# A change to a kernel

A Trainium2 kernel in raw Bass. Each change is traced through the code before it is run; then its result is given, and at the end why.

## The reference

~~~python
import numpy as np
import jax
import jax.numpy as jnp
def _softmax(x, axis=-1):
    return jax.nn.softmax(x, axis=axis)
def _gelu(x):
    return jax.nn.gelu(x, approximate=True)
def _silu(x):
    return jax.nn.silu(x)
def _sigmoid(x):
    return jax.nn.sigmoid(x)
def _layernorm(x, axis=-1, eps=1e-05):
    m = jnp.mean(x, axis=axis, keepdims=True)
    v = jnp.var(x, axis=axis, keepdims=True)
    return (x - m) / jnp.sqrt(v + eps)
def _scatter_add(tgt, idx, src, axis=0):
    return tgt.at[idx].add(src)
def _segment_sum(src, seg, n):
    return jax.ops.segment_sum(src, seg, n)
kernel_name = 'mk_adj_preln_d1_adj_r2_eeea70'
def setup_inputs(seed: int=0):
    np.random.seed(seed)
    _w = jnp.asarray
    def _rec_inputs():
        import jax
        import jax.numpy as jnp
        _gk = jax.random.key(seed)
        x = -0.0005207 + 1.001 * jax.random.normal(jax.random.fold_in(_gk, 1), (4096, 128), jnp.float32)
        _a = jax.random.bernoulli(jax.random.fold_in(_gk, 2), 0.00195312, (4096, 4096))
        adj = _a.astype(jnp.int32)
        return (x, adj)
    x, adj = _rec_inputs()
    def _L0_gnn_setup():
        import jax, jax.numpy as jnp
        import numpy as np
        ALPHA = 0.2
        MASK_VAL = -9000000000000000.0
        key = jax.random.key(seed)
        k1, k2, k3, k4 = jax.random.split(key, 4)
        N, Fin, Fout = (4096, 128, 128)
        h = jax.random.normal(k1, (N, Fin), dtype=jnp.float32)
        adj = jax.random.randint(k2, (N, N), 0, 2, dtype=jnp.int32)
        W = jax.random.normal(k3, (Fin, Fout), dtype=jnp.float32) * 0.06
        a = jax.random.normal(k4, (2 * Fout, 1), dtype=jnp.float32) * 0.06
        return {'h': h, 'adj': adj, 'W': W, 'a': a}
    _L0_gnn_all = _L0_gnn_setup()
    _L0_gnn_in = {k: v for k, v in _L0_gnn_all.items() if k in ('W', 'a')}
    del _L0_gnn_all
    return {'x': x, 'adj': adj, 'L0_gnn_W': _L0_gnn_in['W'], 'L0_gnn_a': _L0_gnn_in['a']}
def reference(x, adj, L0_gnn_W, L0_gnn_a):
    import jax
    import jax.numpy as jnp
    def _L0_gnn_ref(h, adj, W, a):
        import jax, jax.numpy as jnp
        import numpy as np
        ALPHA = 0.2
        MASK_VAL = -9000000000000000.0
        Fout = W.shape[1]
        Wh = h @ W
        a1, a2 = (a[:Fout, 0], a[Fout:, 0])
        e = (Wh @ a1)[:, None] + (Wh @ a2)[None, :]
        e = jnp.where(e > 0, e, ALPHA * e)
        e = jnp.where(adj > 0, e, MASK_VAL)
        attention = jax.nn.softmax(e, axis=1)
        h_prime = attention @ Wh
        return jax.nn.elu(h_prime)
    h = jnp.maximum(_layernorm(x, axis=-1), 0.0)
    x = x + _L0_gnn_ref(h, adj, L0_gnn_W, L0_gnn_a)
    return x
_drawn_inputs = setup_inputs
def setup_inputs(seed=0):
    import zlib
    import numpy as np
    out = dict(_drawn_inputs(seed))
    spreads = {}
    factors = {}
    for name, (base, spread) in spreads.items():
        noise = np.random.default_rng([zlib.crc32(name.encode()), seed]).standard_normal(out[name].shape)
        drawn = base * np.exp(spread * noise) if base else spread * noise
        out[name] = jnp.asarray(drawn.astype(out[name].dtype))
    for name, factor in factors.items():
        out[name] = (out[name] * factor).astype(out[name].dtype)
    return out
~~~

## The kernel

This version passes the check below. Parts that the changes do not touch are left out, as marked.

~~~python
from contextlib import ExitStack
import math
import concourse.bass as bass
from concourse import mybir
ALU = mybir.AluOpType
ACT = mybir.ActivationFunctionType
AX = mybir.AxisListType
F32 = mybir.dt.float32
F16 = mybir.dt.float16
BF16 = mybir.dt.bfloat16
I32 = mybir.dt.int32
U32 = mybir.dt.uint32
U8 = mybir.dt.uint8
P = 128
BT = 4
BLOCK = BT * P
CT = 2 * BT
CHUNK = CT * P
EPS = 1e-5
ALPHA = 0.2
B = 1.0 - ALPHA
LOG_WEIGHT = 7.5 * math.log(2.0)
LOG_VALUE = 10.0 * math.log(2.0)
SEED = 2.0 ** -50
WEIGHT_RANGE = (0.6, 60000.0)
VALUE_SQUARES = 60000.0 ** 2
VALUE_RMS = 4.0
MASKED = 9e15
RING = 4
WORDS = 4
PT = 3
def bass_graph_attention(nc: bass.Bass, x: bass.AP, adj: bass.AP, w: bass.AP, a: bass.AP, out: bass.AP):
    N, F = x.shape
    T = N // P
    NB = N // BLOCK
    G = NB // 2
    C = N // CHUNK
    U = NB
    V = F + 1
    W2 = F + 2
    VP = 160
    LO, HI = 0, 1
    BANKS = ((0, 3), (3, 6), (6, 8))
    assert F == P and w.shape == (F, F) and N == 4096
    x_v = x.rearrange("(b p q) f -> b p q f", p=P, q=BT)
    out_v = out.rearrange("(c b p q) f -> c p b q f", b=2, p=P, q=BT)
    adj_v = adj.rearrange("(c b p q) (u j) -> c b u p q j", b=2, p=P, q=BT, j=BLOCK)
    adj_rows_v = adj.rearrange("(b p q) j -> b p q j", p=P, q=BT)
    out_rows_v = out.rearrange("(b p q) f -> b p q f", p=P, q=BT)
    with ExitStack() as ctx:
        def sb(name, shape, dt):
            return ctx.enter_context(nc.sbuf_tensor(name, shape, dt))
        def ps(name, shape, dt):
            return ctx.enter_context(nc.psum_tensor(name, shape, dt))
        def sem(name):
            return ctx.enter_context(nc.semaphore(name))
        x_sb = sb("x_sb", [P, T, F], F32)
        raw = sb("raw", [P, RING, CT, BLOCK], I32)
        mask = sb("mask", [P, RING, CT, BLOCK], U8)
        words = sb("words", [P, WORDS, CHUNK], F32)
        g_row = sb("g_row", [P, N], F32)
        val = sb("val", [P, T, 2, VP], F16)
        wh_sb = sb("wh_sb", [P, T, W2], F32)
        h_t = sb("h_t", [P, 4, BLOCK], F32)
        hn = sb("hn", [P, 2, BT, F], F32)
        v32 = sb("v32", [P, 2, CT, F], F32)
        num = sb("num", [P, CT, V], F32)
        hp = sb("hp", [P, CT, F], F32)
        neg = sb("neg", [P, CT, F], F32)
# ... lines 70 to 77 left out
        step_bias = sb("step_bias", [P, 1], F32)
# ... lines 79 to 88 left out
        gq_word = sb("gq_word", [P, 2, T], F32)
# ... lines 90 to 109 left out
        mask_t = ps("mask_t", [P, 2, 2, 512], F32)
        aux = acc[:, 3, :]
        words_h = words[:].bitcast(F16).rearrange("p s (i e) -> p s i e", e=2)
        gq_word_h = gq_word[:].bitcast(F16).rearrange("p u (t e) -> p u t e", e=2)
        mask_pairs = mask[:].bitcast(BF16).rearrange("p s t (j h) -> p s t j h", h=2)
        maskt_pairs = mask_t[:].bitcast(BF16)
        maskt_bytes = mask_t[:].bitcast(U8).rearrange("p s h (i e) -> p s h i e", e=2)
        def acc_tile(t):
            return acc[:, t // PT, (t % PT) * V:(t % PT + 1) * V]
        def acc_bank(k):
            t0, t1 = BANKS[k]
            return acc[:, k, 0:(t1 - t0) * V].rearrange("p (t v) -> p t v", v=V)
        def projected(bank, n):
            return bank[:, 0:n * W2].rearrange("p (t f) -> p t f", f=W2)
        def group(g):
            return slice(g * CT, (g + 1) * CT)
        def turned_bank(b):
            return mask_t[:, 1, b % 2, :]
        x_in = [sem(f"x_in{b}") for b in range(NB)]
        w_in = sem("w_in")
        raw_in = [[sem(f"raw_in{s}_{k}") for k in range(2)] for s in range(RING)]
        first_bytes = sem("first_bytes")
        act_bytes = sem("act_bytes")
        turned = sem("turned")
        words_ready = sem("words_ready")
        words_free = sem("words_free")
# ... lines 136 to 151 left out
        ht_ps = sem("ht_ps")
# ... lines 153 to 156 left out
        word_ready = sem("word_ready")
# ... lines 158 to 161 left out
        vl_ready = sem("vl_ready")
        z_ready = sem("z_ready")
        spread_ps = sem("spread_ps")
        grow_ready = sem("grow_ready")
        wh_sum = sem("wh_sum")
        mean_ps = sem("mean_ps")
# ... lines 168 to 173 left out
        sum_ready = sem("sum_ready")
        res_ready = sem("res_ready")
        less_one = sem("less_one")
# ... lines 177 to 179 left out
        last_res = sem("last_res")
        out_done = sem("out_done")
# ... lines 182 to 198 left out
        gen_res = sem("gen_res")
        gen_out = sem("gen_out")
        GEN_STEPS = 10
        OUT_DMAS = C - 1 + 4
        block = ctx.enter_context(nc.Block())
        def wait_bank(engine, c, k):
            if k < 2:
                engine.wait_ge(acc_done, 2 * c + k + 1)
            else:
                engine.wait_ge(words_free, U * BT * (c + 1))
        @block.sync
        def _(sp):
            def load_x(b):
                sp.dma_start(x_sb[:, b * BT:(b + 1) * BT, :], x_v[b]).then_inc(x_in[b], 16)
            def load_raw(n, k):
                sp.dma_start(raw[:, n % RING, k * BT:(k + 1) * BT], adj_v[n // U, k, n % U]).then_inc(raw_in[n % RING][k], 16)
            for b in range(4):
                load_x(b)
            load_raw(0, 0)
            for b in range(4, 6):
                load_x(b)
            load_raw(0, 1)
            for b in range(6, NB):
                load_x(b)
            for n in range(1, C * U):
                for k in range(2):
                    if n == RING and k == 0:
                        sp.wait_ge(first_bytes, 1)
                    elif n >= RING:
                        sp.wait_ge(act_bytes, 2 * (n - RING) + k)
                    load_raw(n, k)
            last = x_sb[:, (C - 1) * CT:C * CT]
            sp.wait_ge(last_res, 1)
            sp.dma_start(out_v[C - 1, :, 0, 0:3], last[:, 0:3]).then_inc(out_done, 16)
            sp.wait_ge(last_res, 2)
            sp.dma_start(out_v[C - 1, :, 0, 3:4], last[:, 3:4]).then_inc(out_done, 16)
            sp.dma_start(out_v[C - 1, :, 1, 0:2], last[:, 4:6]).then_inc(out_done, 16)
            sp.wait_ge(last_res, 3)
            sp.dma_start(out_v[C - 1, :, 1, 2:4], last[:, 6:8]).then_inc(out_done, 16)
            sp.wait_ge(general_ready, 1)
            with sp.If(sp.value_load(general[0:1, 0:1], min_val=0, max_val=1) > 0):
                sp.wait_ge(out_done, 16 * OUT_DMAS)
                with sp.Fori(0, NB) as b:
                    with sp.Fori(0, BT) as q:
                        sp.wait_ge(gen_res, b * BT + q + 1)
                        sp.nop(nofuse=True)
                        sp.dma_start(adj_rows, adj_rows_v[bass.ds(b, 1), :, bass.ds(q, 1)].rearrange("g p q j -> (g p q) j")
                                     ).then_inc(gen_in, 16)
                        sp.dma_start(x_tile, x_v[bass.ds(b, 1), :, bass.ds(q, 1)].rearrange("g p q f -> (g p q) f")
                                     ).then_inc(gen_in, 16)
                        sp.wait_ge(gen_res, b * BT + q + 2)
                        sp.nop(nofuse=True)
                        sp.dma_start(out_rows_v[bass.ds(b, 1), :, bass.ds(q, 1)].rearrange("g p q f -> (g p q) f"), res_tile
                                     ).then_inc(gen_out, 16)
                        sp.wait_ge(gen_out, (b * BT + q + 1) * 16)
                        sp.nop(nofuse=True)
            sp.wait_ge(out_done, 16 * OUT_DMAS)
        @block.gpsimd
        def _(pool):
            nc.gpsimd.memset(ident[:], 0.0).then_inc(ident_ready, 1)
            pool.wait_ge(ident_ready, 1)
            nc.gpsimd.affine_select(out=ident[:], in_=ident[:], compare_op=ALU.not_equal, fill=1.0, base=0,
                                    pattern=[[-1, P]], channel_multiplier=1).then_inc(ident_ready, 1)
            pool.wait_ge(ident_ready, 2)
            nc.gpsimd.tensor_copy(ident_b[:], ident[:]).then_inc(ident_ready, 1)
            nc.gpsimd.memset(ones[:], 1.0)
            nc.gpsimd.memset(seed_row[:], SEED).then_inc(consts, 1)
            pool.sem_inc(hp_ready, 1)
            def inverse_deviation(i, t0, t1):
                pool.wait_ge(var_ready, i + 1)
                nc.gpsimd.tensor_tensor(half_rstd[:, t0:t1], var4[:, t0:t1], minus_half[:, 0:t1 - t0], ALU.pow).then_inc(rstd_ready, 1)
            def centre(b):
                pool.wait_ge(mean_in, b // 2 + 2)
                pool.wait_ge(ht_ps, b - 1)
                for q in range(2, BT):
                    t = b * BT + q
                    last = nc.gpsimd.tensor_scalar(hn[:, b % 2, q], x_sb[:, t], -2.0, twice[:, t:t + 1], ALU.mult, ALU.add)
                last.then_inc(hn_pool, 1)
# ... lines 277 to 301 left out
            for i, n in enumerate((4, 2, 1)):
                pool.wait_ge(wh_sum, G - 1 + i)
                nc.gpsimd.tensor_tensor(total[:, 0:n], total[:, 0:n], total[:, n:2 * n], ALU.add).then_inc(wh_sum, 1)
            def tail(c):
                pool.wait_ge(rz_ready, c + 1)
                nc.gpsimd.tensor_tensor(hp[:], num[:, :, 0:F], rz[:].unsqueeze(2).broadcast_to([P, CT, F]), ALU.mult
                                        ).then_inc(hp_ready, 1)
                pool.wait_ge(hp_ready, c + 2)
                pool.nop(nofuse=True)
                nc.gpsimd.tensor_scalar(neg[:], hp[:], 0.0, None, ALU.min).then_inc(neg_ready, 1)
                pool.wait_ge(pos_ready, c + 1)
                nc.gpsimd.tensor_tensor(hp[:], hp[:], x_sb[:, group(c)], ALU.add).then_inc(sum_ready, 1)
                pool.wait_ge(res_ready, c + 1)
            pool.wait_ge(squares_ready, G)
            for c in range(C - 1):
                tail(c)
            nc.gpsimd.tensor_scalar(hp[:], x_sb[:, (C - 1) * CT:C * CT], -1.0, None, ALU.add).then_inc(less_one, 1)
            pool.drain().then_inc(pool_done, 1)
        @block.scalar
        def _(act):
# ... lines 322 to 325 left out
            def centre(b):
                act.wait_ge(mean_in, b + 1 if b < 2 else b // 2 + 2)
                if b >= 2:
                    act.wait_ge(ht_ps, b - 1)
                for q in range(2) if b >= 2 else range(2, BT):
                    t = b * BT + q
                    last = nc.scalar.activation(hn[:, b % 2, q], x_sb[:, t], ACT.Identity, scale=-2.0, bias=twice[:, t:t + 1])
                last.then_inc(hn_act, 1)
            def rectify(b):
                act.wait_ge(ht_ps, b + 1)
                if b >= 4:
                    act.wait_ge(wh_ps, 3 * (b // 2 - 2) + 3)
                nc.scalar.activation(h_t[:, b % 4], turned_bank(b), ACT.Relu, scale=-1.0).then_inc(ht_ready, 1)
            def exponentials(g0, g1):
                act.wait_ge(wh_ready, 3 * g1)
                tt = slice(g0 * CT, g1 * CT)
                f1, f2 = (wh_sb[:, tt, F + u] for u in range(2))
                for row, f, scale, bias in ((gq[:, 0, tt], f1, -B, log_weight), (gq[:, 1, tt], f2, B, log_weight),
                                            (dv[:, tt], f2, ALPHA, log_value)):
                    nc.scalar.activation(row, f, ACT.Exp, scale=scale, bias=bias[:, 0:1]).then_inc(exps_ready, 1)
            def high_values(g, t0, t1):
                if g == 0:
                    act.wait_ge(v32_first, t1 // BT)
                else:
                    act.wait_ge(v32_ready, g)
                nc.scalar.copy(val[:, g * CT + t0:g * CT + t1, 0, 0:F], v32[:, g % 2, t0:t1]).then_inc(vh_ready, 1)
            def to_bytes(c, u, k):
                n = c * U + u
                act.wait_ge(raw_in[u % RING][k], (2 * c + u // RING + 1) * 16)
                if n >= RING:
                    act.wait_ge(turned, n - RING + 1)
                nc.scalar.activation(mask[:, u % RING, k * BT:(k + 1) * BT], raw[:, u % RING, k * BT:(k + 1) * BT], ACT.Sign,
                                     scale=1.0, bias=step_bias[:, 0:1]).then_inc(act_bytes, 1)
            def row_copy(g, k):
                act.wait_ge(spread_ps, 2 * g + k + 1)
                nc.scalar.copy(g_row[:, g * CHUNK + k * 512:g * CHUNK + (k + 1) * 512], mask_t[:, 0, k, :] if g == 0 else aux
                               ).then_inc(grow_ready, 1)
            def square(g):
                if g >= 1:
                    act.wait_ge(squares_ready, g)
                nc.scalar.activation(neg[:], val[:, group(g), 0, 0:F], ACT.Square, accum_out=squares[:, g:g + 1]
                                     ).then_inc(squares_ready, 1)
            centre(0)
            centre(1)
            act.wait_ge(wt_ps, 1)
            nc.scalar.copy(wa_t[:], aux[:, 0:W2]).then_inc(wt_ready, 1)
            rectify(0)
            act.wait_ge(wa_ps, 1)
# ... lines 374 to 409 left out
            for g in range(G):
                square(g)
            def tail(c):
                act.wait_ge(neg_ready, c + 1)
                nc.scalar.activation(hp[:], hp[:], ACT.Relu).then_inc(pos_ready, 1)
                nc.scalar.activation(neg[:], neg[:], ACT.Exp).then_inc(ex_ready, 1)
            def store(c):
                act.wait_ge(res_ready, c + 1)
                act.dma_start(out_v[c].rearrange("p b q f -> p b (q f)"),
                              x_sb[:, group(c)].rearrange("p (b q) f -> p b (q f)", b=2)).then_inc(out_done, 16)
            for c in range(1, C):
                for u in range(6):
                    for k in range(2):
                        to_bytes(c, u, k)
                tail(c - 1)
                for u in range(6, U):
                    for k in range(2):
                        to_bytes(c, u, k)
                store(c - 1)
            nc.scalar.activation(warm[:], warm[:], ACT.Exp).then_inc(warm_ready, 1)
            act.drain().then_inc(act_done, 1)
            for k, (t0, t1) in enumerate(BANKS):
# ... lines 432 to 452 left out
        def _(dve):
            links = [0]
            def link(ins):
                links[0] += 1
                ins.then_inc(dve_chain, 1)
                dve.wait_ge(dve_chain, links[0])
# ... lines 459 to 463 left out
            def row_halves(b):
                dve.wait_ge(x_in[b], 16)
                for t in range(b * BT, (b + 1) * BT):
                    last = nc.vector.bn_stats(stats[:, t, :], x_sb[:, t, :])
                return last
            def moments(i, t0, t1):
                tt = slice(t0, t1)
                nc.vector.tensor_tensor(twice[:, tt], stats[:, tt, 1], stats[:, tt, 4], ALU.add).then_inc(mean_in, 1)
                link(nc.vector.tensor_tensor(apart[:, tt], stats[:, tt, 1], stats[:, tt, 4], ALU.subtract))
                nc.vector.scalar_tensor_tensor(spread_sq[:, tt], stats[:, tt, 2], F * EPS, stats[:, tt, 5], ALU.add, ALU.add)
                link(nc.vector.tensor_tensor(apart[:, tt], apart[:, tt], apart[:, tt], ALU.mult))
                nc.vector.scalar_tensor_tensor(var4[:, tt], spread_sq[:, tt], 4.0 / F, apart[:, tt], ALU.mult, ALU.add
                                               ).then_inc(var_ready, 1)
            def centre(b):
                dve.wait_ge(mean_in, b + 1)
                for q in range(2):
                    t = b * BT + q
                    last = nc.vector.tensor_scalar(hn[:, b % 2, q], x_sb[:, t], -2.0, twice[:, t:t + 1], ALU.mult, ALU.add)
                last.then_inc(hn_dve, 1)
            def keep_projected(g, k):
                t0, t1 = BANKS[k]
                tt = slice(g * CT + t0, g * CT + t1)
                dve.wait_ge(wh_ps, 3 * g + k + 1)
                dve.wait_ge(rstd_ready, g + 2 if g else 1 + (t1 > BT))
                nc.vector.tensor_tensor(wh_sb[:, tt], projected(acc[:, k, :], t1 - t0),
                                        half_rstd[:, tt].unsqueeze(2).broadcast_to([P, t1 - t0, W2]), ALU.mult).then_inc(wh_ready, 1)
            def make_words(g0, g1, exps):
                tt = slice(g0 * CT, g1 * CT)
                dve.wait_ge(exps_ready, exps - 1)
                link(nc.vector.tensor_scalar(gq_hi[:, :, tt].bitcast(U32), gq[:, :, tt].bitcast(U32), 0xFFFFE000, None,
                                             ALU.bitwise_and))
                nc.vector.tensor_copy(gq_word_h[:, :, tt, HI], gq_hi[:, :, tt]).then_inc(word_ready, 1)
                nc.vector.tensor_tensor(gq_word_h[:, :, tt, LO], gq[:, :, tt], gq_hi[:, :, tt], ALU.subtract).then_inc(word_ready, 1)
            def split_weights_sums(g0, g1, exps):
                tt = slice(g0 * CT, g1 * CT)
                dve.wait_ge(exps_ready, exps)
                link(nc.vector.tensor_copy(val[:, tt, 0, F], dv[:, tt]))
                nc.vector.tensor_tensor(val[:, tt, 1, F], dv[:, tt], val[:, tt, 0, F], ALU.subtract).then_inc(z_ready, 1)
            def first_values(k):
                tt = slice(k * BT, (k + 1) * BT)
                dve.wait_ge(exps_ready, 3)
                nc.vector.tensor_tensor(v32[:, 0, tt], wh_sb[:, tt, 0:F], dv[:, tt].unsqueeze(2).broadcast_to([P, BT, F]), ALU.mult
                                        ).then_inc(v32_first, 1)
            def first_low_values(k):
                tt = slice(k * BT, (k + 1) * BT)
                dve.wait_ge(vh_ready, k + 1)
                nc.vector.tensor_tensor(val[:, tt, 1, 0:F], v32[:, 0, tt], val[:, tt, 0, 0:F], ALU.subtract).then_inc(vl_first, 1)
            def weights(c, u, q):
                n = c * U + u
                if q % 2 == 0:
                    if q == 0:
                        dve.wait_ge(turned, n + 1)
                if n >= 1:
                    dve.wait_ge(words_free, 4 * n + q - WORDS + 1)
                t = u * BT + q
                nc.vector.scalar_tensor_tensor(words[:, q], g_row[:, c * CHUNK:(c + 1) * CHUNK], gq_word[:, 1, t:t + 1],
                                               maskt_bytes[:, u % 2, q // 2, :, q % 2], ALU.max, ALU.mult).then_inc(words_ready, 1)
            def take_sums(c):
                dve.wait_ge(hp_ready, c + 1)
                for k, (t0, t1) in enumerate(BANKS):
                    wait_bank(dve, c, k)
                    nc.vector.tensor_tensor(num[:, t0:t1], acc_bank(k), seed_row[:].unsqueeze(1).broadcast_to([P, t1 - t0, V]), ALU.add
                                            ).then_inc(acc_free, 1)
                dve.wait_ge(acc_free, 3 * c + 3)
                nc.vector.reciprocal(rz[:], num[:, :, F]).then_inc(rz_ready, 1)
            def result(c):
                dve.wait_ge(ex_ready, c + 1)
                dve.wait_ge(sum_ready, c + 1)
                nc.vector.scalar_tensor_tensor(x_sb[:, group(c)], neg[:], -1.0, hp[:], ALU.add, ALU.add
                                               ).then_inc(res_ready, 1)
            for b in range(2):
                link(row_halves(b))
# ... lines 536 to 540 left out
            for k in range(3):
                keep_projected(0, k)
            dve.wait_ge(raw_in[0][0], 16)
            nc.vector.tensor_scalar(mask[:, 0, 0:BT], raw[:, 0, 0:BT], 0, None, ALU.is_gt).then_inc(first_bytes, 1)
            make_words(0, 1, 3)
# ... lines 546 to 567 left out
            for u in range(1, U):
                for q in range(BT):
# ... lines 570 to 573 left out
                    if (u, q) == (7, 2):
                        dve.wait_ge(mean_ps, 1)
                        dve.wait_ge(consts, 6)
                        nc.vector.tensor_scalar(seed_row[:, 0:F], aux[:, 0:F], SEED / N, None, ALU.mult).then_inc(mean_ready, 1)
                    weights(0, u, q)
            dve.wait_ge(mean_ready, 1)
            for c in range(1, C):
                dve.wait_ge(grow_ready, 2 * c + 2)
                for u in range(U):
                    for q in range(BT):
                        weights(c, u, q)
                        if (u, q) == (0, 2):
                            take_sums(c - 1)
                        if (u, q) == (4, 3):
                            result(c - 1)
            dve.wait_ge(squares_ready, G)
            W = 2 * T
# ... lines 591 to 593 left out
            link(nc.vector.tensor_scalar(in_range[:, W:W + G], squares[:], VALUE_SQUARES, None, ALU.is_le))
            nc.vector.tensor_reduce(check[:, 0:1], in_range[:], AX.X, ALU.add)
            nc.vector.tensor_reduce(check[:, 1:2], squares[:], AX.X, ALU.add).then_inc(check_ready, 1)
            last = (C - 1) * CT
            def last_result(k):
                t0, t1 = BANKS[k]
                dve.wait_ge(last_ex, k + 1)
                nc.vector.scalar_tensor_tensor(x_sb[:, last + t0:last + t1], neg[:, t0:t1], 1.0, hp[:, t0:t1], ALU.min, ALU.add
                                               ).then_inc(last_res, 1)
            dve.wait_ge(less_one, 1)
            for k, (t0, t1) in enumerate(BANKS):
                dve.wait_ge(acc_done, 2 * (C - 1) + k + 1)
                link(nc.vector.tensor_tensor(num[:, t0:t1], acc_bank(k), seed_row[:].unsqueeze(1).broadcast_to([P, t1 - t0, V]), ALU.add))
                nc.vector.reciprocal(rz[:, t0:t1], num[:, t0:t1, F]).then_inc(last_rz, 1)
            dve.wait_ge(last_rz, 3)
            for t in range(t0, t1):
# ... lines 610 to 630 left out
                    def then(ins):
                        step[0] += 1
                        ins.then_inc(gen_step, 1)
                        dve.wait_ge(gen_step, t * GEN_STEPS + step[0])
# ... lines 635 to 660 left out
        def _(pe):
# ... lines 662 to 683 left out
            def spread_words(g, k):
                pe.wait_ge(word_ready, 4 if g else 2)
                bank = mask_t[:, 0, k, :] if g == 0 else aux
                for q in range(BT):
                    t = g * CT + k * BT + q
                    last = nc.tensor.transpose(bank[:, q * P:(q + 1) * P], gq_word[:, 0, t:t + 1].broadcast_to([P, P]), ident[:])
                last.then_inc(spread_ps, 1)
            def turn(c, u):
                n = c * U + u
                pe.wait_ge(act_bytes, 2 * n + 1)
                if n >= 2:
                    pe.wait_ge(words_ready, 4 * (n - 1))
                for h in range(2):
                    for t in range(CT):
                        last = nc.tensor.transpose(maskt_pairs[:, u % 2, h, t * P:(t + 1) * P], mask_pairs[:, u % RING, t, :, h], ident_b[:])
                last.then_inc(turned, 1)
            def product(c, u, q):
                n = c * U + u
                first = (u, q) == (0, 0)
                pe.wait_ge(words_ready, 4 * n + q + 1)
                tile = u * BT + q
                for t in range(CT):
                    if first and t % PT == 0:
                        if c == 0:
                            pe.wait_ge(wh_ready, 3 * (G - 1) + t // PT + 1)
                        else:
                            pe.wait_ge(acc_free, 3 * (c - 1) + t // PT + 1)
                    high = words_h[:, q, t * P:(t + 1) * P, HI]
                    low = words_h[:, q, t * P:(t + 1) * P, LO]
                    nc.tensor.matmul(acc_tile(t), high, val[:, tile, 0, 0:V], start=first and t % PT == 0, stop=False, skip_group_check=True)
                    nc.tensor.matmul(acc_tile(t), high, val[:, tile, 1, 0:V], start=False, stop=False, skip_group_check=True)
                    last = nc.tensor.matmul(acc_tile(t), low, val[:, tile, 0, 0:V], start=False, stop=False, skip_group_check=True)
                    if (u, q) == (U - 1, BT - 1) and t in (2, 5):
                        last.then_inc(acc_done, 1)
                last.then_inc(words_free, 1)
            def last_product():
                product(C - 1, U - 1, 0)
                for t in range(CT):
                    for q in range(1, BT):
                        if t == 0:
                            pe.wait_ge(words_ready, BT * (C * U - 1) + q + 1)
                        tile = (U - 1) * BT + q
                        high = words_h[:, q, t * P:(t + 1) * P, HI]
                        low = words_h[:, q, t * P:(t + 1) * P, LO]
                        nc.tensor.matmul(acc_tile(t), high, val[:, tile, 0, 0:V], start=False, stop=False, skip_group_check=True)
                        nc.tensor.matmul(acc_tile(t), high, val[:, tile, 1, 0:V], start=False, stop=False, skip_group_check=True)
                        last = nc.tensor.matmul(acc_tile(t), low, val[:, tile, 0, 0:V], start=False, stop=False, skip_group_check=True)
                    if t in (2, 5, 7):
                        last.then_inc(acc_done, 1)
            def keep_awake(n):
                for _ in range(n):
                    nc.tensor.matmul(mask_t[:, 0, 0, :], ident_b[:], ident_b[:].unsqueeze(1).broadcast_to([P, BT, P]), start=True, stop=True)
# ... lines 736 to 738 left out
            nc.tensor.transpose(aux[:, 0:F], w_sb[:, 0:F], ident[:])
            nc.tensor.transpose(aux[:, F:W2], a_sb[:], ident[0:2, 0:2]).then_inc(wt_ps, 1)
            keep_awake(2)
            pe.wait_ge(wt_ready, 1)
# ... lines 743 to 766 left out
            for u in range(U):
# ... lines 768 to 777 left out
                for q in range(BT):
# ... lines 779 to 788 left out
                    if (u, q) == (6, 3):
                        pe.wait_ge(grow_ready, 2 * G)
                        pe.wait_ge(wh_sum, G + 2)
                        nc.tensor.matmul(aux[:, 0:F], ones[:].broadcast_to([P, P]), v32[:, 0, 0], start=True, stop=True
                                         ).then_inc(mean_ps, 1)
            for c in range(1, C):
                for u in range(U):
                    if (c, u) == (C - 1, U - 1):
                        last_product()
                    else:
                        turn(c, u + 1)
                        for q in range(BT):
                            product(c, u, q)
            pe.wait_ge(check_ready, 1)
            pe.wait_ge(mean_ready, 1)
            nc.tensor.matmul(aux[0:1, 0:2], ones[:], check[:], start=True, stop=True).then_inc(check_ps, 1)
            pe.wait_ge(general_ready, 1)
            with pe.If(pe.value_load(general[0:1, 0:1], min_val=0, max_val=1) > 0):
                for t in range(T):
                    pe.wait_ge(gen_row, t + 1)
                    nc.tensor.transpose(acc[:, 1, 0:P], wh_sb[:, t, F + 1:W2].broadcast_to([P, P]), ident[:]).then_inc(gen_spread, 1)
                pe.wait_ge(gen_row, T + 1)
                with pe.Fori(0, T) as t:
# ... lines 812 to 823 left out
_INS = ['x', 'adj', 'L0_gnn_W', 'L0_gnn_a']
_OUTS = [((4096, 128), 'float32')]
def kernel(**inputs):
# ... lines 827 to 832 left out
    for name in _INS:
        a = _np.ascontiguousarray(inputs[name])
        arrays[f"in_{name}_dram"] = a
        args.append(nc.dram_tensor(f"in_{name}_dram", a.shape, _mybir.dt.from_np(a.dtype), kind="ExternalInput").ap())
    for i, (shape, dtype) in enumerate(_OUTS):
        dt = _mybir.dt.from_np(_np.dtype(dtype))
        args.append(nc.dram_tensor(f"out_{i}_dram", shape, dt, kind="ExternalOutput").ap())
# ... lines 840 to 844 left out
~~~

## The check

Each version is built for the chip and then run in the instruction-level simulator with its race detector on. The run must end, and the outputs must be finite and agree with the reference within bounds. A version can fail by a data race, a semaphore race, a deadlock, NaN or inf, wrong values, a read of memory that it has not written, or a refusal by the build. The simulator fills memory that was never written with NaN and refuses most reads of bytes that still belong to an earlier tile. The race detector takes semaphore waits and drains, with what follows from them, as order. Queue order serves between TensorE's matmuls and transposes, except in the row-tile case below; on another engine it does not order a compute instruction's write after an earlier compute instruction's read, whatever the distance. It also counts as data races, when nothing orders them, two engines on one PSUM bank and 32-partition quadrant, reads included; two matmuls from different row tiles of one tiling mode into one bank and quadrant; and two Pool instructions in which different Q7 cores both read or both write the same 16 partitions, the cores being counted from each operand's start partition. A wait on an engine's compute instruction covers its earlier compute instructions. Most reads of SBUF or PSUM bytes last written under another tensor's name are refused, padding included.

## Change 1, to the kernel above

~~~diff
--- before.py
+++ after.py
@@ -27,6 +27,7 @@
 VALUE_RMS = 4.0
 MASKED = 9e15
 RING = 4
+QUARTER = 32
 WORDS = 4
 PT = 3
 def bass_graph_attention(nc: bass.Bass, x: bass.AP, adj: bass.AP, w: bass.AP, a: bass.AP, out: bass.AP):
@@ -36,6 +37,8 @@
     G = NB // 2
     C = N // CHUNK
     U = NB
+    NA = U + U // 2
+    NS = (C * U - NA) // 4
     V = F + 1
     W2 = F + 2
     VP = 160
@@ -45,6 +48,10 @@
     x_v = x.rearrange("(b p q) f -> b p q f", p=P, q=BT)
     out_v = out.rearrange("(c b p q) f -> c p b q f", b=2, p=P, q=BT)
     adj_v = adj.rearrange("(c b p q) (u j) -> c b u p q j", b=2, p=P, q=BT, j=BLOCK)
+    adj_lin = adj.rearrange("(c p t) (u j) -> c u p t j", p=P, t=CT, j=BLOCK)
+    x_lin = x.rearrange("(c p t) f -> c p (t f)", p=P, t=CT)
+    out_lin = out.rearrange("(c p t) f -> c p (t f)", p=P, t=CT)
+    adj_set = adj.rearrange("(c h r t) (s k j) -> c s h k r t j", h=4, r=QUARTER, t=CT, k=4, j=BLOCK)
     adj_rows_v = adj.rearrange("(b p q) j -> b p q j", p=P, q=BT)
     out_rows_v = out.rearrange("(b p q) f -> b p q f", p=P, q=BT)
     with ExitStack() as ctx:
@@ -54,16 +61,22 @@
             return ctx.enter_context(nc.psum_tensor(name, shape, dt))
         def sem(name):
             return ctx.enter_context(nc.semaphore(name))
-        x_sb = sb("x_sb", [P, T, F], F32)
+        first = sb("first", [P, 5 * CHUNK], F32)
+        x_sb = first[:, 0:T * F].rearrange("p (t f) -> p t f", f=F)
+        hn = first[:, T * F:5 * CHUNK].rearrange("p (b q f) -> p b q f", b=2, q=BT)
+        val_set = first[:].bitcast(F16).rearrange("p (t e v) -> p t e v", t=T, e=2)
+        word_set = first[:].bitcast(F32).rearrange("p (t e v) -> p t e v", t=T, e=2)
         raw = sb("raw", [P, RING, CT, BLOCK], I32)
         mask = sb("mask", [P, RING, CT, BLOCK], U8)
         words = sb("words", [P, WORDS, CHUNK], F32)
         g_row = sb("g_row", [P, N], F32)
         val = sb("val", [P, T, 2, VP], F16)
+        val_flat = val[:].rearrange("p t e v -> p (t e v)")
+        val_word = val_flat.bitcast(F32).rearrange("p (t e v) -> p t e v", t=T, e=2)
         wh_sb = sb("wh_sb", [P, T, W2], F32)
-        h_t = sb("h_t", [P, 4, BLOCK], F32)
-        hn = sb("hn", [P, 2, BT, F], F32)
-        v32 = sb("v32", [P, 2, CT, F], F32)
+        second = sb("second", [P, 4 * CHUNK], F32)
+        h_t = second[:, 0:2 * CHUNK].rearrange("p (b i) -> p b i", b=4)
+        v32 = second[:, 2 * CHUNK:4 * CHUNK].rearrange("p (g t f) -> p g t f", g=2, t=CT)
         num = sb("num", [P, CT, V], F32)
         hp = sb("hp", [P, CT, F], F32)
         neg = sb("neg", [P, CT, F], F32)
@@ -113,6 +126,10 @@
         gq_word_h = gq_word[:].bitcast(F16).rearrange("p u (t e) -> p u t e", e=2)
         mask_pairs = mask[:].bitcast(BF16).rearrange("p s t (j h) -> p s t j h", h=2)
         maskt_pairs = mask_t[:].bitcast(BF16)
+        maskt_quads = mask_t[:].rearrange("p s h x -> p s (h x)").bitcast(U32)
+        maskt_fourths = mask_t[:].rearrange("p s h x -> p s (h x)").bitcast(U8).rearrange("p s (i e) -> p s e i", e=4)
+        set_bytes = [second[:].bitcast(U8).rearrange("p (h t j) -> p h t j", h=RING, t=CT), mask]
+        set_quads = [second[:].bitcast(U32), mask[:].rearrange("p h t j -> p (h t j)").bitcast(U32)]
         maskt_bytes = mask_t[:].bitcast(U8).rearrange("p s h (i e) -> p s h i e", e=2)
         def acc_tile(t):
             return acc[:, t // PT, (t % PT) * V:(t % PT + 1) * V]
@@ -125,9 +142,20 @@
             return slice(g * CT, (g + 1) * CT)
         def turned_bank(b):
             return mask_t[:, 1, b % 2, :]
+        def rows_of(c):
+            if c == 0:
+                return x_sb[:, 0:CT]
+            t0 = T * VP // 2 + c % 2 * CHUNK
+            return val_flat.bitcast(F32)[:, t0:t0 + CHUNK].rearrange("p (t f) -> p t f", f=F)
         x_in = [sem(f"x_in{b}") for b in range(NB)]
         w_in = sem("w_in")
         raw_in = [[sem(f"raw_in{s}_{k}") for k in range(2)] for s in range(RING)]
+        set_in = [sem(f"set_in{h}") for h in range(RING)]
+        set_turned = sem("set_turned")
+        pad_clear = sem("pad_clear")
+        pad_ready = sem("pad_ready")
+        val_moved = [sem(f"val_moved{k}") for k in range(2)]
+        rows_in = [sem(f"rows_in{c}") for c in range(C)]
         first_bytes = sem("first_bytes")
         act_bytes = sem("act_bytes")
         turned = sem("turned")
@@ -199,7 +227,8 @@
         gen_res = sem("gen_res")
         gen_out = sem("gen_out")
         GEN_STEPS = 10
-        OUT_DMAS = C - 1 + 4
+        OUT_DMAS = C - 1 + 3
+        SP_QUARTERS, ACT_QUARTERS = (0, 1), (2, 3)
         block = ctx.enter_context(nc.Block())
         def wait_bank(engine, c, k):
             if k < 2:
@@ -211,7 +240,15 @@
             def load_x(b):
                 sp.dma_start(x_sb[:, b * BT:(b + 1) * BT, :], x_v[b]).then_inc(x_in[b], 16)
             def load_raw(n, k):
-                sp.dma_start(raw[:, n % RING, k * BT:(k + 1) * BT], adj_v[n // U, k, n % U]).then_inc(raw_in[n % RING][k], 16)
+                rows = adj_v[0, k, n] if n < U else adj_lin[n // U, n % U][:, k * BT:(k + 1) * BT]
+                sp.dma_start(raw[:, n % RING, k * BT:(k + 1) * BT], rows).then_inc(raw_in[n % RING][k], 16)
+            def move_values(b):
+                k = b // 4
+                for l in range(4):
+                    sp.dma_start(val_set[b % 4 * QUARTER:(b % 4 + 1) * QUARTER, 16 * k + 4 * l:16 * k + 4 * l + 4],
+                                 val[l::4, b * BT:(b + 1) * BT]).then_inc(val_moved[k], 16)
+            def load_rows(c):
+                sp.dma_start(rows_of(c).rearrange("p t f -> p (t f)"), x_lin[c]).then_inc(rows_in[c], 16)
             for b in range(4):
                 load_x(b)
             load_raw(0, 0)
@@ -220,21 +257,38 @@
             load_raw(0, 1)
             for b in range(6, NB):
                 load_x(b)
-            for n in range(1, C * U):
+            for n in range(1, NA):
                 for k in range(2):
                     if n == RING and k == 0:
                         sp.wait_ge(first_bytes, 1)
                     elif n >= RING:
                         sp.wait_ge(act_bytes, 2 * (n - RING) + k)
                     load_raw(n, k)
-            last = x_sb[:, (C - 1) * CT:C * CT]
-            sp.wait_ge(last_res, 1)
-            sp.dma_start(out_v[C - 1, :, 0, 0:3], last[:, 0:3]).then_inc(out_done, 16)
-            sp.wait_ge(last_res, 2)
-            sp.dma_start(out_v[C - 1, :, 0, 3:4], last[:, 3:4]).then_inc(out_done, 16)
-            sp.dma_start(out_v[C - 1, :, 1, 0:2], last[:, 4:6]).then_inc(out_done, 16)
-            sp.wait_ge(last_res, 3)
-            sp.dma_start(out_v[C - 1, :, 1, 2:4], last[:, 6:8]).then_inc(out_done, 16)
+            for n in range(NA, C * U):
+                sp.wait_ge(act_bytes, 2 * (n - RING) + 1)
+                for k in SP_QUARTERS:
+                    sp.dma_start(raw[k * QUARTER:(k + 1) * QUARTER, n % RING], adj_set[n // U, n % U // 4, n % 4, k]).then_inc(set_in[n % RING], 16)
+                if n == NA + 1:
+                    sp.wait_ge(vl_ready, G - 1)
+                    sp.wait_ge(pad_ready, 2)
+                    sp.wait_ge(ht_ps, NB)
+                    for b in range(4, NB):
+                        move_values(b)
+                if n == NA + 4:
+                    sp.wait_ge(words_free, U * BT)
+                    sp.wait_ge(val_moved[1], 16 * 16)
+                    load_rows(1)
+                    load_rows(2)
+                if n == NA + 7:
+                    sp.wait_ge(out_done, 16)
+                    for b in range(4):
+                        move_values(b)
+            sp.wait_ge(out_done, 2 * 16)
+            load_rows(C - 1)
+            last = out_lin[C - 1].rearrange("p (t f) -> p t f", f=F)
+            for k, (t0, t1) in enumerate(BANKS):
+                sp.wait_ge(last_res, k + 1)
+                sp.dma_start(last[:, t0:t1], rows_of(C - 1)[:, t0:t1]).then_inc(out_done, 16)
             sp.wait_ge(general_ready, 1)
             with sp.If(sp.value_load(general[0:1, 0:1], min_val=0, max_val=1) > 0):
                 sp.wait_ge(out_done, 16 * OUT_DMAS)
@@ -263,6 +317,7 @@
             nc.gpsimd.tensor_copy(ident_b[:], ident[:]).then_inc(ident_ready, 1)
             nc.gpsimd.memset(ones[:], 1.0)
             nc.gpsimd.memset(seed_row[:], SEED).then_inc(consts, 1)
+            nc.gpsimd.memset(val_word[:, :, :, V // 2:VP // 2], 0.0).then_inc(pad_clear, 1)
             pool.sem_inc(hp_ready, 1)
             def inverse_deviation(i, t0, t1):
                 pool.wait_ge(var_ready, i + 1)
@@ -310,12 +365,15 @@
                 pool.nop(nofuse=True)
                 nc.gpsimd.tensor_scalar(neg[:], hp[:], 0.0, None, ALU.min).then_inc(neg_ready, 1)
                 pool.wait_ge(pos_ready, c + 1)
-                nc.gpsimd.tensor_tensor(hp[:], hp[:], x_sb[:, group(c)], ALU.add).then_inc(sum_ready, 1)
+                if c >= 1:
+                    pool.wait_ge(rows_in[c], 16)
+                nc.gpsimd.tensor_tensor(hp[:], hp[:], rows_of(c), ALU.add).then_inc(sum_ready, 1)
                 pool.wait_ge(res_ready, c + 1)
             pool.wait_ge(squares_ready, G)
             for c in range(C - 1):
                 tail(c)
-            nc.gpsimd.tensor_scalar(hp[:], x_sb[:, (C - 1) * CT:C * CT], -1.0, None, ALU.add).then_inc(less_one, 1)
+            pool.wait_ge(rows_in[C - 1], 16)
+            nc.gpsimd.tensor_scalar(hp[:], rows_of(C - 1), -1.0, None, ALU.add).then_inc(less_one, 1)
             pool.drain().then_inc(pool_done, 1)
         @block.scalar
         def _(act):
@@ -356,10 +414,29 @@
                     act.wait_ge(turned, n - RING + 1)
                 nc.scalar.activation(mask[:, u % RING, k * BT:(k + 1) * BT], raw[:, u % RING, k * BT:(k + 1) * BT], ACT.Sign,
                                      scale=1.0, bias=step_bias[:, 0:1]).then_inc(act_bytes, 1)
+            def set_to_bytes(n):
+                i, h = (n - NA) // 4, n % 4
+                act.wait_ge(set_in[h], 64 * (i + 1))
+                if i == 0:
+                    act.wait_ge(mean_ps, 1)
+                elif i == 1:
+                    act.wait_ge(turned, NA - RING + h + 1)
+                else:
+                    act.wait_ge(set_turned, 4 * (i - 1))
+                for k in range(2):
+                    nc.scalar.activation(set_bytes[i % 2][:, h, k * BT:(k + 1) * BT], raw[:, h, k * BT:(k + 1) * BT], ACT.Sign,
+                                         scale=1.0, bias=step_bias[:, 0:1]).then_inc(act_bytes, 1)
+            def load_set(n):
+                act.wait_ge(act_bytes, 2 * (n - RING) + 1)
+                for k in ACT_QUARTERS:
+                    act.dma_start(raw[k * QUARTER:(k + 1) * QUARTER, n % RING], adj_set[n // U, n % U // 4, n % 4, k]).then_inc(set_in[n % RING], 16)
             def row_copy(g, k):
                 act.wait_ge(spread_ps, 2 * g + k + 1)
-                nc.scalar.copy(g_row[:, g * CHUNK + k * 512:g * CHUNK + (k + 1) * 512], mask_t[:, 0, k, :] if g == 0 else aux
-                               ).then_inc(grow_ready, 1)
+                if g == 0:
+                    nc.scalar.copy(g_row[:, k * 512:(k + 1) * 512], mask_t[:, 0, k, :]).then_inc(grow_ready, 1)
+                else:
+                    nc.scalar.copy(g_row[:, g * CHUNK:(g + 1) * CHUNK].rearrange("p (l q k h) -> p k l q h", l=2, q=BT, k=2)[:, k],
+                                   aux.rearrange("p (q h l) -> p l q h", q=BT, l=2)).then_inc(grow_ready, 1)
             def square(g):
                 if g >= 1:
                     act.wait_ge(squares_ready, g)
@@ -415,17 +492,30 @@
                 nc.scalar.activation(neg[:], neg[:], ACT.Exp).then_inc(ex_ready, 1)
             def store(c):
                 act.wait_ge(res_ready, c + 1)
-                act.dma_start(out_v[c].rearrange("p b q f -> p b (q f)"),
-                              x_sb[:, group(c)].rearrange("p (b q) f -> p b (q f)", b=2)).then_inc(out_done, 16)
-            for c in range(1, C):
-                for u in range(6):
-                    for k in range(2):
-                        to_bytes(c, u, k)
-                tail(c - 1)
-                for u in range(6, U):
-                    for k in range(2):
-                        to_bytes(c, u, k)
-                store(c - 1)
+                if c == 0:
+                    act.dma_start(out_v[c].rearrange("p b q f -> p b (q f)"),
+                                  rows_of(c).rearrange("p (b q) f -> p b (q f)", b=2)).then_inc(out_done, 16)
+                else:
+                    act.dma_start(out_lin[c], rows_of(c).rearrange("p t f -> p (t f)")).then_inc(out_done, 16)
+            for n in range(U, NA):
+                for k in range(2):
+                    to_bytes(1, n % U, k)
+                if n >= U + 1:
+                    load_set(n + RING - 1)
+            for n in range(NA, C * U):
+                set_to_bytes(n)
+                if n - 1 + RING < C * U:
+                    load_set(n - 1 + RING)
+                if n == NA + 1:
+                    tail(0)
+                if n == NA + 3:
+                    store(0)
+                if n == NA + 11:
+                    tail(1)
+                if n == NA + 15:
+                    store(1)
+            tail(2)
+            store(2)
             nc.scalar.activation(warm[:], warm[:], ACT.Exp).then_inc(warm_ready, 1)
             act.drain().then_inc(act_done, 1)
             for k, (t0, t1) in enumerate(BANKS):
@@ -497,8 +587,11 @@
             def split_weights_sums(g0, g1, exps):
                 tt = slice(g0 * CT, g1 * CT)
                 dve.wait_ge(exps_ready, exps)
+                dve.wait_ge(pad_clear, 1)
                 link(nc.vector.tensor_copy(val[:, tt, 0, F], dv[:, tt]))
                 nc.vector.tensor_tensor(val[:, tt, 1, F], dv[:, tt], val[:, tt, 0, F], ALU.subtract).then_inc(z_ready, 1)
+                dve.wait_ge(word_ready, 4 if g0 else 2)
+                nc.vector.tensor_copy(val_word[:, tt, 0, V // 2 + 1], gq_word[:, 1, tt]).then_inc(pad_ready, 1)
             def first_values(k):
                 tt = slice(k * BT, (k + 1) * BT)
                 dve.wait_ge(exps_ready, 3)
@@ -508,16 +601,31 @@
                 tt = slice(k * BT, (k + 1) * BT)
                 dve.wait_ge(vh_ready, k + 1)
                 nc.vector.tensor_tensor(val[:, tt, 1, 0:F], v32[:, 0, tt], val[:, tt, 0, 0:F], ALU.subtract).then_inc(vl_first, 1)
+            def turn_set(n):
+                i, m = (n - NA) // 4, n % 4
+                if m == 0:
+                    dve.wait_ge(act_bytes, 2 * (n + 3) + 1)
+                dve.wait_ge(words_ready, 4 * (n - 1))
+                nc.vector.transpose(maskt_quads[:, n % 2].rearrange("p (t h r) -> p t h r", h=4, r=QUARTER),
+                                    set_quads[i % 2].rearrange("p (h t j m) -> p m t h j", h=4, t=CT, m=4)[:, m]).then_inc(set_turned, 1)
             def weights(c, u, q):
                 n = c * U + u
-                if q % 2 == 0:
-                    if q == 0:
+                if q == 0:
+                    if n < NA:
                         dve.wait_ge(turned, n + 1)
+                    else:
+                        dve.wait_ge(set_turned, n - NA + 1)
+                        if n in (NA, 2 * U):
+                            dve.wait_ge(val_moved[u // 4], 16 * 16)
                 if n >= 1:
                     dve.wait_ge(words_free, 4 * n + q - WORDS + 1)
                 t = u * BT + q
-                nc.vector.scalar_tensor_tensor(words[:, q], g_row[:, c * CHUNK:(c + 1) * CHUNK], gq_word[:, 1, t:t + 1],
-                                               maskt_bytes[:, u % 2, q // 2, :, q % 2], ALU.max, ALU.mult).then_inc(words_ready, 1)
+                if n < NA:
+                    word, bytes_t = gq_word[:, 1, t:t + 1], maskt_bytes[:, u % 2, q // 2, :, q % 2]
+                else:
+                    word, bytes_t = word_set[:, t, 0, V // 2 + 1:V // 2 + 2], maskt_fourths[:, u % 2, q]
+                nc.vector.scalar_tensor_tensor(words[:, q], g_row[:, c * CHUNK:(c + 1) * CHUNK], word, bytes_t, ALU.max, ALU.mult
+                                               ).then_inc(words_ready, 1)
             def take_sums(c):
                 dve.wait_ge(hp_ready, c + 1)
                 for k, (t0, t1) in enumerate(BANKS):
@@ -529,7 +637,7 @@
             def result(c):
                 dve.wait_ge(ex_ready, c + 1)
                 dve.wait_ge(sum_ready, c + 1)
-                nc.vector.scalar_tensor_tensor(x_sb[:, group(c)], neg[:], -1.0, hp[:], ALU.add, ALU.add
+                nc.vector.scalar_tensor_tensor(rows_of(c), neg[:], -1.0, hp[:], ALU.add, ALU.add
                                                ).then_inc(res_ready, 1)
             for b in range(2):
                 link(row_halves(b))
@@ -581,10 +689,13 @@
                 dve.wait_ge(grow_ready, 2 * c + 2)
                 for u in range(U):
                     for q in range(BT):
+                        n = c * U + u
+                        if q == BT - 1 and NA <= n + 1 < C * U:
+                            turn_set(n + 1)
                         weights(c, u, q)
                         if (u, q) == (0, 2):
                             take_sums(c - 1)
-                        if (u, q) == (4, 3):
+                        if (u, q) == ((3, 2) if c == 1 else (4, 3)):
                             result(c - 1)
             dve.wait_ge(squares_ready, G)
             W = 2 * T
@@ -594,11 +705,10 @@
             link(nc.vector.tensor_scalar(in_range[:, W:W + G], squares[:], VALUE_SQUARES, None, ALU.is_le))
             nc.vector.tensor_reduce(check[:, 0:1], in_range[:], AX.X, ALU.add)
             nc.vector.tensor_reduce(check[:, 1:2], squares[:], AX.X, ALU.add).then_inc(check_ready, 1)
-            last = (C - 1) * CT
             def last_result(k):
                 t0, t1 = BANKS[k]
                 dve.wait_ge(last_ex, k + 1)
-                nc.vector.scalar_tensor_tensor(x_sb[:, last + t0:last + t1], neg[:, t0:t1], 1.0, hp[:, t0:t1], ALU.min, ALU.add
+                nc.vector.scalar_tensor_tensor(rows_of(C - 1)[:, t0:t1], neg[:, t0:t1], 1.0, hp[:, t0:t1], ALU.min, ALU.add
                                                ).then_inc(last_res, 1)
             dve.wait_ge(less_one, 1)
             for k, (t0, t1) in enumerate(BANKS):
@@ -702,6 +812,9 @@
                 first = (u, q) == (0, 0)
                 pe.wait_ge(words_ready, 4 * n + q + 1)
                 tile = u * BT + q
+                if n in (NA, 2 * U) and q == 0:
+                    pe.wait_ge(val_moved[u // 4], 16 * 16)
+                v = val if n < NA else val_set
                 for t in range(CT):
                     if first and t % PT == 0:
                         if c == 0:
@@ -710,9 +823,9 @@
                             pe.wait_ge(acc_free, 3 * (c - 1) + t // PT + 1)
                     high = words_h[:, q, t * P:(t + 1) * P, HI]
                     low = words_h[:, q, t * P:(t + 1) * P, LO]
-                    nc.tensor.matmul(acc_tile(t), high, val[:, tile, 0, 0:V], start=first and t % PT == 0, stop=False, skip_group_check=True)
-                    nc.tensor.matmul(acc_tile(t), high, val[:, tile, 1, 0:V], start=False, stop=False, skip_group_check=True)
-                    last = nc.tensor.matmul(acc_tile(t), low, val[:, tile, 0, 0:V], start=False, stop=False, skip_group_check=True)
+                    nc.tensor.matmul(acc_tile(t), high, v[:, tile, 0, 0:V], start=first and t % PT == 0, stop=False, skip_group_check=True)
+                    nc.tensor.matmul(acc_tile(t), high, v[:, tile, 1, 0:V], start=False, stop=False, skip_group_check=True)
+                    last = nc.tensor.matmul(acc_tile(t), low, v[:, tile, 0, 0:V], start=False, stop=False, skip_group_check=True)
                     if (u, q) == (U - 1, BT - 1) and t in (2, 5):
                         last.then_inc(acc_done, 1)
                 last.then_inc(words_free, 1)
@@ -725,9 +838,9 @@
                         tile = (U - 1) * BT + q
                         high = words_h[:, q, t * P:(t + 1) * P, HI]
                         low = words_h[:, q, t * P:(t + 1) * P, LO]
-                        nc.tensor.matmul(acc_tile(t), high, val[:, tile, 0, 0:V], start=False, stop=False, skip_group_check=True)
-                        nc.tensor.matmul(acc_tile(t), high, val[:, tile, 1, 0:V], start=False, stop=False, skip_group_check=True)
-                        last = nc.tensor.matmul(acc_tile(t), low, val[:, tile, 0, 0:V], start=False, stop=False, skip_group_check=True)
+                        nc.tensor.matmul(acc_tile(t), high, val_set[:, tile, 0, 0:V], start=False, stop=False, skip_group_check=True)
+                        nc.tensor.matmul(acc_tile(t), high, val_set[:, tile, 1, 0:V], start=False, stop=False, skip_group_check=True)
+                        last = nc.tensor.matmul(acc_tile(t), low, val_set[:, tile, 0, 0:V], start=False, stop=False, skip_group_check=True)
                     if t in (2, 5, 7):
                         last.then_inc(acc_done, 1)
             def keep_awake(n):
@@ -796,7 +909,8 @@
                     if (c, u) == (C - 1, U - 1):
                         last_product()
                     else:
-                        turn(c, u + 1)
+                        if c * U + u + 1 < NA:
+                            turn(c, u + 1)
                         for q in range(BT):
                             product(c, u, q)
             pe.wait_ge(check_ready, 1)
~~~

### Trace

1. Hunks in order.
   - Constants: QUARTER=32, NA=12, NS=5.
   - DRAM views: `adj_lin`, `x_lin`, `out_lin`, `adj_set`.
   - `first` holds `x_sb`, `hn` and later `val_set`; `second` holds `h_t`, `v32` and later set bytes.
   - mask_t and byte views; `rows_of`; new semaphores; OUT_DMAS=6.
   - SP: quarter loads, `move_values`, `load_rows`, stores.
   - Pool: pad memset and row waits.
   - ACT: `set_to_bytes`, `load_set`, permuted `row_copy`, new order of tails and stores.
   - DVE: pad word, `turn_set`, `weights`, `result`.
   - PE: `v = val if n < NA else val_set`, and fewer `turn` calls.

2. Sizes. `first` is 5120 floats: `x_sb` 0..4095, `hn` 4096..5119. As F16 it is 10240 = 32*2*160, so `val_set` fits exactly. `second` is 4096 floats = 16384 bytes = 4*8*512. The old separate tensors sum to the same bytes, and every alias is a view of one named tensor, so the name rule is met.

3. Is the set layout right? For n=12: c=1, s=1, h=0. Slot h, partition 32k+r holds row 256h+8r+t and column 2048s+512k+j. `set_quads` at m gives column 16j+4m+e, and the 32x32 transpose sends it to partition 32k+j, position 128t+32h+r. `move_values` puts val[l+4j, 4b+q], row 512b+16j+4l+q, at partition 32(b%4)+j, tile 16(b//4)+4l+q. With l=m and q=e these agree.

4. Does `g_row` follow the new row order? Source position 128q+2h+l stands for row 512k+4(2h+l)+q, that is p'=64k+h, t'=4l+q. The destination `(l q k h)` is 512l+128q+64k+h = 128t'+p'. Chunks 1 to 3 match `x_lin` and `out_lin`; chunk 0 keeps its old order.

5. Operands. `nc.vector.transpose` writes U32 into PSUM, a 4-byte type the Trainium skill's PSUM page permits for VectorE. The input steps 4 elements and has three free dims; whether the builder takes that form for 32x32 blocks is not stated by the Trainium skill. The U8 read of `maskt_fourths` spans two adjacent banks with one PSUM tensor input.

6. Are all bytes copied by `move_values` written? F16 columns 128..159 of both halves get the pad memset. `pad_clear` precedes the DVE writes of column 128, and float 65 takes `gq_word`, released by `pad_ready` 2. Columns 0..127 come from high and low values; SP waits `vl_ready` G-1 (its increments and the `split_weights_sums` call sites are left out). The pad float is read as `word_set[..., 65]` at n>=12, after `val_moved`.

7. Does the first move overwrite live rows? Blocks 4..7 fill floats 2560..5119, covering x tiles 20..31 and `hn`. `sp.wait_ge(ht_ps, NB)` follows the last transpose of `hn`, hence the centring reads. Floats 0..1023, chunk 0's residual, are spared until the second move, which waits `out_done` 16.

8. May that wait be met by another store? `store(1)` is issued after `set_to_bytes(27)`, which needs SP's n=27 loads, issued after this wait at n=19. Only `store(0)` can meet 16.

9. `rows_of`: c=1 and c=3 use val floats 3584..4607, c=2 uses 2560..3583, so tiles 16..28. n=8..11 read val tiles 0..15 only; `words_free` 32 covers chunk 0, and `val_moved[1]` 256 covers all sixteen moves. The squares precede ACT's byte conversion of n=12, which SP has awaited as act_bytes 25.

10. Slot reuse. act_bytes after tile n is 2n+1 since DVE converts the first half tile. `load_set(12)` waits 17, tile 8. Set 1 into `mask` waits turned 9..12; set 2 into `second` waits set_turned 4. Set 0 waits `mean_ps`, which PE raises after the projections and group-3 products have begun; that supports the ends of the `h_t` and `v32` reads, with part of the chain left out. `set_in[h]` rises by 64 per set, and the next set's loads follow the prior ACT read.

11. PSUM slots: `turn_set(12)` writes slot 0 after `words_ready` 44, so weights(10) have finished, while PE's last `turn(11)` uses slot 1. `turn_set(13)` uses slot 1 after words_ready 48. No PE transpose remains beyond n=11.

12. Deadlock? `turn_set(12)`, at n=11 q=3, waits act_bytes 31, past ACT's `tail(0)`; that tail needs `take_sums(0)` at n=8, and `result(0)` is at n=11 q=2, earlier. `turn_set(16)` needs n=19 bytes, whose SP loads precede the wait on `out_done`. In the last chunk `turn_set(28)` needs n=31 bytes, which need set_turned 12. Tail(1) needs take_sums(1) at n=16, reached before result(1) at n=20. No cycle is seen.

13. Now the second count on `out_done`: `sp.wait_ge(out_done, 2 * 16)` followed by `load_rows(C - 1)`, which overwrites the bytes `store(1)` reads. Does anything keep `store(2)` behind this wait? `store(2)` follows `res_ready` 3, from `result(2)` at n=28 q=3. That chain needs `rows_in[2]`, take_sums(2) and all set loads, so SP has issued n=31's loads and sits at this wait. Nothing requires SP to have passed it.

14. Does `store(1)` finish before `store(2)` starts? Both are ACT DMAs raising one semaphore. ACT never waits on `out_done`, and `res_ready` orders only the sources. The Trainium skill's DMA page says completion is not FIFO per issuing engine, and that two in-flight DMAs sharing a semaphore let a later one's increments fill an earlier one's count. After store(0)'s 16, the remaining 16 can come from store(1) or store(2), or parts of both. Then `load_rows(3)` may write `rows_of(1)` while store(1) reads. In likely timing store(1) is far ahead, but that is not order.

15. Other DMA counts are not exposed so: `rows_in[c]` has one DMA each, `val_moved[k]` is awaited at its whole total, and the final `out_done` wait takes all six stores.

16. Weighing: layouts, aliases and waits otherwise hold on the printed lines. The fault met first is the partial wait of 32 on a counter that `store(2)` can also raise, a semaphore race with a possible data race behind it. A lesser doubt is the transpose operand's form. The forecast is a report on the semaphore; a pass remains possible if the detector orders DMAs of one queue.

Verdict before the run: it fails with a semaphore race (chance of passing: 40 in 100).

### Result

The version passed the check.

## Why change 1 passed

A near version failed with a data race:

~~~text
RaceCondition: Single-core race (core 0)
WRITE(mask_t) without proper synchronization with prior op READ(mask_t) which is DVE instruction #144, but this WRITE is only synchronized with DVE instructions through #143.
[cut]
~~~

From that version to this one:

~~~diff
--- before.py
+++ after.py
@@ -606,4 +606,5 @@
                 if m == 0:
                     dve.wait_ge(act_bytes, 2 * (n + 3) + 1)
+                dve.wait_ge(words_ready, 4 * (n - 1))
                 nc.vector.transpose(maskt_quads[:, n % 2].rearrange("p (t h r) -> p t h r", h=4, r=QUARTER),
                                     set_quads[i % 2].rearrange("p (h t j m) -> p m t h j", h=4, t=CT, m=4)[:, m]).then_inc(set_turned, 1)
~~~

The delicate place is the rewrite of a mask slot that DVE itself still reads. `turn_set(n)` writes `maskt_quads[:, n % 2]`, the slot whose last reader is `weights` of tile n-2 at q = 3. It is issued on the same engine, after `weights` (n-1, 2). The check's rule is that queue order on an engine other than TensorE does not order a compute instruction's write after an earlier compute instruction's read.

Without the added line, the latest wait that reaches back is `dve.wait_ge(words_free, 4 * n + q - WORDS + 1)`. For tile 11, q = 2 it asks 43. PE's 43rd product itself waited for `words_ready` 43, so reads through (10, 2) are covered. The read at (10, 3) is the 44th and falls outside.

The near version's message shows the same gap of one: the write is synchronized through #143 while the read is #144. That #144 is tile 10's last read is likely; the message does not name it. `dve.wait_ge(words_ready, 4 * (n - 1))` asks 44 for n = 12 and closes it. It cannot block: those 44 increments come from DVE instructions already issued.

The trace in hindsight. Step 14 was wrong in "the remaining 16 can come from store(1) or store(2), or parts of both." It assumed that nothing else separates the two stores. `load_set(31)` is issued from ACT after `store(1)`, and `set_to_bytes(31)` waits for `set_in[3]` at 320, its whole total, before `store(2)`. Store and quarter load have outer dims of 128 and 32, so 16 engines each. The DMA page says descriptors are consumed in ring order and each increment lands after that engine's earlier writes. So `store(1)` has raised its 16 before `store(2)` is issued, and 32 has one meaning. Step 16's fault therefore goes. Whether the detector reasons this way is not shown; no chip run was made.

Step 11 named the right wait but did not count what `words_free` already covered, so it missed that one read hung on it. Step 5's doubt over the transpose operand did not come true in this run.

To carry over. When a DVE write reuses a slot DVE itself reads, count which read the existing cross-engine waits cover last. Before calling a shared DMA count ambiguous, look for a fully awaited later DMA on the same queue and engines, issued between the two.
